# A change to a kernel

A Trainium2 kernel in raw Bass. Each change is traced through the code before it is run; then its result is given, and at the end why.

## The inputs

From the reference program:

~~~python
kernel_name = 'mk_metaformer_d1_conv_nchw768_r4_6ead0f'
~~~

The reference program's inputs, by name, type and shape:

~~~text
x: float32 [8, 192, 16, 16]
L0_conv_Wq: float32 [192, 192]
L0_conv_Wk: float32 [192, 192]
L0_conv_Wv: float32 [192, 192]
L0_conv_Wo_w: float32 [192, 192]
L0_conv_Wo_b: float32 [192]
L0_conv_rel_pos_bias: float32 [12, 225]
L0_conv_rel_coords: int32 [64, 64]
L0_ffn_Ws: float32 [192, 9]
L0_ffn_bs: float32 [9]
L0_ffn_W1: float32 [9, 192, 768]
L0_ffn_b1: float32 [9, 768]
L0_ffn_W2: float32 [9, 768, 192]
L0_ffn_b2: float32 [9, 192]
~~~

## The kernel

This version passes the check below. Parts that the changes do not touch are left out, as marked.

~~~python
from contextlib import ExitStack
import concourse.bass as bass
from concourse import mybir
F32 = mybir.dt.float32
F16 = mybir.dt.float16
I32 = mybir.dt.int32
U32 = mybir.dt.uint32
ALU = mybir.AluOpType
ACT = mybir.ActivationFunctionType
AX = mybir.AxisListType.X
B, C, IMG = 8, 192, 16
WS, NH = 8, 12
HD = C // NH
L = WS * WS
T = 128
NT = B * IMG * IMG // T
TPI = IMG * IMG // T
CH = 96
NE, FF = 9, 768
NF = FF // 128
NR = (NT * T + (NE - 1) * (T - 1)) // T
TBL = (2 * WS - 1) ** 2
TH = (TBL + 1) // 2
HG = 4
RG = HG * HD
GW = HG * L
# ... lines 27 to 29 left out
VW = HD + 1
PASSES = ((0, 0), (0, 1), (1, 0))
SF = 64.0
S_SCALE = 1.0 / float(HD) ** 0.5
LC = C - 128
TAIL = 128 - LC
HW = C + LC
XW = HW + C + TAIL
ONE = HW + C
KB = LC + 2
DRAIN = 5
DRAIN_STEP = NT + 2
LAST_TILE_STEP = NT + NR + 2
ER = 32
HI, MIX, BIAS, LO = range(4)
X_HI, X_MIX, X_LO, X_BIAS = range(4)
PACKED = ((HI, X_HI, 128), (LO, X_HI, 128), (HI, X_LO, 128), (MIX, X_MIX, 128), (BIAS, X_BIAS, KB))
def packed_transposes(pe, bank, rows, ident16):
    for block in range(4):
        mm = pe.transpose(bank[:, block, :], rows[:, block * 128:(block + 1) * 128], ident16[:, :])
    return mm
def to_windows(ap):
    return ap.rearrange("p (w i j) -> p i w j", w=2, j=WS)
# ... lines 53 to 60 stand in the diff
        def sbw(name, shape, dt):
            return whole.enter_context(nc.sbuf_tensor(name, shape, dt))
        def sem(name):
            return whole.enter_context(nc.semaphore(name))
        ident = sbw("ident", [128, 128], F32)
        ident16 = sbw("ident16", [128, 128], F16)
        ones16 = sbw("ones16", [128, 128], F16)
        w1s = sbw("w1s", [128, NE, 4, FF], F16)
        w1stage = sbw("w1stage", [128, 2, FF], F32)
        w2stage = sbw("w2stage", [128, NF, C], F32)
        b2s = sbw("b2s", [128, C], F16)
        pid = sbw("pid", [128, 1], F32)
        ohc = sbw("ohc", [128, T], F16)
        w2s = sbw("w2s", [128, NE, 2, NF, C], F16)
        x2 = sbw("x2", [128, NT, C], F32)
        xhl = sbw("xhl", [128, NT, XW], F16)
        xhT = sbw("xhT", [128, NT, 4, T], F16)
        lg = sbw("lg", [128, NT, NE], F32)
        tri = sbw("tri", [128, 128], F16)
        ltm = sbw("ltm", [128, NE, NE], F32)
        eio = sbw("eio", [128, NE], F32)
        kio = sbw("kio", [128, NT], F32)
# ... lines 83 to 90 stand in the diff
        fused(nc, stage_1, stage_2, whole)
def fused(nc, stage_1, stage_2, whole):
    block = whole.enter_context(nc.Block())
# ... lines 94 to 108 left out
    def _(dve):
        tile = stage_2["vector"](dve)
        stage_1["vector"](dve, tile)
        for n in range(DRAIN, LAST_TILE_STEP):
            tile(n)
    @block.tensor
    def _(pe):
        tile = stage_2["tensor"](pe)
        stage_1["tensor"](pe, tile)
# ... lines 118 to 126 stand in the diff
        g[n] for n in ("x", "Wo_b", "rpb", "rel", "Ws", "bs", "W1", "b1", "W2", "b2"))
    mats = [g["Wq"], g["Wk"], g["Wv"], g["Wo_w"]]
    bias_by_head, b1_rows = g["bias_by_head"], g["b1_rows"]
# ... lines 130 to 133 left out
    HP = 32
    LG = L // 4
    PR = 2 * HD
    with ExitStack() as ctx:
        def sb(name, shape, dt):
            return ctx.enter_context(nc.sbuf_tensor(name, shape, dt))
        def pb(name, cols, dt=F32):
            return g["whole"].enter_context(nc.psum_tensor(name, [128, cols], dt))
        def sem(name):
            return g["whole"].enter_context(nc.semaphore(name))
# ... lines 144 to 152 left out
        on = sb("on", [128, C], F32)
# ... lines 154 to 181 left out
        zeros = xhT[:, NT - 2:, :, :].rearrange("p t b n -> p (t b n)")[:, 0:FF]
# ... lines 183 to 214 left out
        main_loaded = [sem("main_loaded0"), sem("main_loaded1")]
        tail_loaded = [sem("tail_loaded0"), sem("tail_loaded1")]
# ... lines 217 to 223 stand in the diff
        tails_ready = sem("tails_ready")
        wt_mm = sem("wt_mm")
        wt_kept = sem("wt_kept")
        small_hi = sem("small_hi")
        small_lo = sem("small_lo")
# ... lines 229 to 282 left out
        xh_lo = sem("xh_lo")
# ... lines 284 to 324 left out
        def sync_part(sp):
# ... lines 326 to 393 left out
            sp.wait_ge(small_lo, 6)
# ... lines 395 to 400 left out
            for e in range(2, NE):
                if e + 1 < B:
# ... lines 403 to 407 left out
                else:
                    load_w2(e)
                    load_tail(e)
# ... lines 411 to 417 stand in the diff
                sp.wait_ge(main_loaded[i], 16 * loads)
                sp.wait_ge(tail_loaded[i], 16 * 2 * loads)
                sp.wait_ge(w2_loaded[i], 16 * loads)
            sp.wait_ge(first_tail_copied, 16)
            sp.wait_ge(tails_copied, 16 * (NE - 2))
        def gpsimd_part(pool):
            pool.memset(ident[:, :], 0.0).then_inc(consts0, 1)
            pool.memset(ident16[:, :], 0.0).then_inc(consts0, 1)
            pool.memset(tri[:, :], 1.0).then_inc(consts0, 1)
            pool.memset(mask8[:, :], 1.0).then_inc(consts0, 1)
            pool.memset(ltm[:, :, :], 1.0).then_inc(consts0, 1)
            pool.memset(zeros, 0.0).then_inc(consts0, 1)
            pool.memset(minus_half[:, :], -0.5).then_inc(consts0, 1)
            pool.wait_ge(consts0, 7)
            for m in (ident, ident16):
                pool.affine_select(out=m[:, :], in_=m[:, :], compare_op=ALU.not_equal, fill=1.0, base=0,
                                   pattern=[[-1, 128]], channel_multiplier=1).then_inc(consts0, 1)
            pool.affine_select(out=tri[:, :], in_=tri[:, :], compare_op=ALU.is_gt, fill=0.0, base=0,
                               pattern=[[1, 128]], channel_multiplier=-1).then_inc(consts0, 1)
            pool.affine_select(out=ltm[:, :, :], in_=ltm[:, :, :], compare_op=ALU.is_gt, fill=0.0, base=0,
                               pattern=[[1, NE], [-1, NE]], channel_multiplier=0).then_inc(consts0, 1)
            pool.affine_select(out=mask8[:, :], in_=mask8[:, :], compare_op=ALU.is_ge, fill=0.0, base=0,
                               pattern=[[-HD, 2 * HG]], channel_multiplier=1).then_inc(consts0, 1)
            pool.wait_ge(consts0, 12)
            pool.affine_select(out=mask8[:, :], in_=mask8[:, :], compare_op=ALU.is_ge, fill=0.0, base=HD - 1,
                               pattern=[[HD, 2 * HG]], channel_multiplier=-1).then_inc(consts0, 1)
            pool.wait_ge(consts0, 13)
            pool.tensor_tensor(mask[:, :], mask8[:, 0:HG], mask8[:, HG:2 * HG], ALU.add).then_inc(consts0, 1)
            pool.wait_ge(consts0, 14)
            pool.tensor_tensor(parity[:, :], mask[:, 0:2], mask[:, 2:HG], ALU.add).then_inc(consts0, 1)
            pool.iota(minus_row[:, :], [[0, 1]], base=0, channel_multiplier=-1,
                      allow_small_or_imprecise_dtypes=True).then_inc(consts0, 1)
            pool.iota(eio[:, :], [[1, NE]], base=0, channel_multiplier=0,
                      allow_small_or_imprecise_dtypes=True).then_inc(consts0, 1)
            pool.iota(kio[:, :], [[T, NT]], base=0, channel_multiplier=0,
                      allow_small_or_imprecise_dtypes=True).then_inc(consts0, 1)
            pool.iota(jio[:, :], [[1, NR]], base=0, channel_multiplier=0,
                      allow_small_or_imprecise_dtypes=True).then_inc(consts0, 1)
# ... lines 456 to 462 stand in the diff
                s = sc[:, t % SB, :].rearrange("p (h m) -> p h m", h=NH)
                pool.tensor_tensor(s, s, mx[:, t % 2, :].unsqueeze(2).to_broadcast([128, NH, L]),
                                   ALU.subtract).then_inc(s_sub, 1)
            def inverse_deviation(t, ln, eps, ready, shifted, done):
                r = rstd[:, ln, t % 2:t % 2 + 1]
                pool.wait_ge(ready, t + 1)
                pool.tensor_scalar(r, mv[:, ln, t % 2, 1:2], eps, None, ALU.add).then_inc(shifted, 1)
# ... lines 470 to 479 left out
            def xh_low(t):
                pool.wait_ge(xh_hi, t + 1)
                pool.tensor_tensor(xhl[:, t, HW:HW + C], xhf[:, :], xhl[:, t, 0:C], ALU.subtract
                                   ).then_inc(xh_lo, 1)
            def split_low(e, k):
# ... lines 485 to 488 left out
                elif k == 1:
                    pool.wait_ge(tail_hi, e + 1)
                    pool.wait_ge(s_sub, 2 * e + FIRST_SPLIT - 1)
                    mix = w1s[LC:128, e, MIX, :]
                    pool.tensor_tensor(mix, tail_stage(e)[LC:128, :], mix, ALU.subtract).then_inc(tail_lo, 1)
                    pool.wait_ge(tail_lo, e + 1)
                else:
                    r = slice((k - 2) * NF // 2, (k - 1) * NF // 2)
                    pool.wait_ge(w2_hi, 2 * e + k - 1)
                    pool.tensor_tensor(w2s[:, e, 1, r, :], w2_stage(e)[:, r, :], w2s[:, e, 0, r, :], ALU.subtract
# ... lines 499 to 506 stand in the diff
                act.dma_start(idx[i], rel.rearrange("l m -> (l m)")[i * HL * L:(i + 1) * HL * L].unsqueeze(0)
                              .to_broadcast([128, HL * L])).then_inc(idx_loaded[i], 16)
            def keep_weights():
                for m, bank in enumerate((p_qk, p_v, p_t[0], p_t[1])):
                    act.wait_ge(wt_mm, m + 1)
                    by_half = bank[0:CH, 0:2 * C].rearrange("p (k o) -> p k o", k=2)
# ... lines 513 to 515 left out
                    else:
                        act.activation(wT[:, :, m * C:(m + 1) * C] if m < 3 else woT[0:CH, :, :], by_half, ACT.Copy
# ... lines 518 to 522 left out
            def small_weights():
                act.wait_ge(small_loaded, 16 * 10)
                act.activation(ws16[:, HI:BIAS + 1, :], wsr[:, :, :], ACT.Copy, scale=SF).then_inc(small_hi, 1)
                act.activation(b2s[:, :], b2stage[:, :], ACT.Copy, scale=SF).then_inc(small_hi, 1)
# ... lines 527 to 571 left out
            def keep_attendedT(t):
# ... lines 573 to 575 left out
                act.activation(oT[0:CH, :, :], p_n[0:CH, 0:2 * T].rearrange("p (k n) -> p k n", k=2),
                               ACT.Copy).then_inc(oT_ready, 1)
            def xh_high(t):
                act.wait_ge(xh_ready, t + 1)
                act.activation(xhl[:, t, C:HW], xhf[:, 128:C], ACT.Copy)
                act.activation(xhl[:, t, 0:C], xhf[:, :], ACT.Copy).then_inc(xh_hi, 1)
            def keep_xhT(t):
                act.wait_ge(xhT_mm, t + 1)
# ... lines 584 to 590 stand in the diff
            def split_high(e, k):
                if k == 0:
                    act.wait_ge(main_loaded[e % 2], 16 * (e // 2 + 1))
# ... lines 594 to 597 left out
                    act.activation(w1s[:, e, HI, :], main_stage(e), ACT.Copy).then_inc(w1_hi, 1)
                elif k == 1:
# ... lines 600 to 602 left out
                    act.activation(w1s[:, e, MIX, :], tail_stage(e), ACT.Copy).then_inc(tail_hi, 1)
                else:
                    if k == 2:
                        act.wait_ge(w2_loaded[e % 2], 16 * (e // 2 + 1))
# ... lines 607 to 624 left out
        def vector_part(dve, tile):
# ... lines 626 to 679 left out
            def head_blocks(t):
# ... lines 681 to 684 left out
                for dst, keys in ((ka, p_qk[:, 2 * T:3 * T]), (kc, p_qk[RG:2 * RG, T:2 * T])):
                    rows = 128 if dst is ka else RG
# ... lines 687 to 761 left out
        def tensor_part(pe, tile):
            pe.wait_ge(consts, 1)
            def transpose_weights():
                pe.wait_ge(watt_loaded, 16 * 4)
                for m, bank in enumerate((p_qk, p_v, p_t[0], p_t[1])):
                    for k in range(2):
                        for r in range(2):
                            mm = pe.transpose(bank[0:CH, k * C + r * CH:k * C + (r + 1) * CH],
# ... lines 770 to 772 left out
                for k in range(2):
                    mm = pe.transpose(p_s[0:TH, k * NH:(k + 1) * NH], tab[:, k * TH:(k + 1) * TH],
                                      ident[0:NH, 0:NH])
                mm.then_inc(tab_mm, 1)
            def position_bias():
# ... lines 778 to 780 left out
                for b, bank in enumerate(BIAS_BANKS):
                    for k in range(2):
                        for a in range(2):
                            for j in range(4):
                                first = j * LG + b * LG // 2
                                mm = pe.matmul(bank[HP * j:HP * (j + 1), :], tab16[:, k, a, :],
# ... lines 787 to 794 left out
            def x_to_tokens(t):
# ... lines 796 to 798 left out
                for k in range(2):
                    cols = xin[:, b % XI, k, (t % TPI) * T:(t % TPI + 1) * T]
                    mm = pe.transpose(p_x[:, k * CH:(k + 1) * CH], cols, ident[0:CH, 0:CH])
                mm.then_inc(xT_mm, 1)
            def normed_to_channels(t):
                pe.wait_ge(xn_ready, t + 1)
                bank_read("normed_to_channels", t, P_N_READ)
                for k in range(2):
                    mm = pe.transpose(to_windows(p_n[0:CH, k * T:(k + 1) * T]), xn[:, k * CH:(k + 1) * CH],
                                      ident[:, :])
                mm.then_inc(xnT_mm, 1)
            def project(t):
# ... lines 811 to 816 left out
                for c in range(3):
                    for k in range(2):
                        mm = pe.matmul(p_qk[:, c * T:(c + 1) * T], wT[:, k, c * 128:(c + 1) * 128], xnT[:, t % 2, k, :],
# ... lines 820 to 823 left out
            def project_values(t):
# ... lines 825 to 829 left out
                for w in range(2):
                    for k in range(2):
                        for h in range(2):
                            mm = pe.matmul(p_v[h * L:(h + 1) * L, w * CH:(w + 1) * CH],
# ... lines 834 to 836 left out
            def score_pairs(t, odd, done):
                for row, chunk, keys, place in ((0, 0, ka, 0), (RG, 0, ka, 2), (0, 1, kc, 1)):
                    r = slice(row + odd * PR, row + odd * PR + PR)
                    first = place * GW + odd * 2 * L
                    for w in range(2):
                        mm = pe.matmul(p_s[w * L:(w + 1) * L, first:first + 2 * L],
# ... lines 843 to 856 left out
            def weights_to_keys(t, h):
# ... lines 858 to 860 left out
                for n in range(3):
                    pair = 3 * h + n
                    mm = pe.transpose(p_t[h][:, n * T:(n + 1) * T],
# ... lines 864 to 875 left out
            def attend(t):
# ... lines 877 to 880 left out
                for n, pair in enumerate(PAIRS):
                    for w in range(2):
                        mm = pe.matmul(p_v[w * L:(w + 1) * L, pair * 2 * VW:(pair + 1) * 2 * VW],
# ... lines 884 to 886 left out
            def attended_to_channels(t):
                pe.wait_ge(o_norm, t + 1)
                bank_read("attended_to_channels", t, P_N_READ)
                for k in range(2):
                    mm = pe.transpose(to_raster(p_n[0:CH, k * T:(k + 1) * T]), on[:, k * CH:(k + 1) * CH],
                                      ident[:, :])
                mm.then_inc(oT_mm, 1)
            def output_projection(t):
                pe.wait_ge(oT_ready, t + 1)
                bank_read("output_projection", t, P_X_READ)
                for k in range(2):
                    mm = pe.matmul(p_x[:, 0:C], oT[0:CH + 1 - k, k, :], woT[0:CH + 1 - k, k, :],
# ... lines 899 to 907 left out
            def logits(t):
                pe.wait_ge(xhT_ready, t + 1)
                bank_read("logits", t, P_X_READ)
                if t == 0:
                    pe.wait_ge(small_lo, 6)
                for n, (w, b, rows) in enumerate(PACKED):
                    mm = pe.matmul(p_x[:, 0:NE], xhT[0:rows, t, b, :], ws16[0:rows, w, :], start=(n == 0),
                                   stop=(n == len(PACKED) - 1))
                mm.then_inc(lg_mm, 1)
# ... lines 917 to 920 left out
            for step in range(STEPS):
# ... lines 922 to 926 left out
                if 0 <= step - DRAIN_STEP < DRAIN:
                    tile(step - DRAIN_STEP)
        return dict(sync=sync_part, gpsimd=gpsimd_part, scalar=scalar_part, vector=vector_part, tensor=tensor_part,
                    p_x=p_x, p_n=p_n, p_qk=p_qk, p_v=p_v, p_s=p_s, p_t=p_t, xhT_ready=xhT_ready, lg_kept=lg_kept,
# ... lines 931 to 951 stand in the diff
        return FIRST + j
    def next_routed(n):
        return TILES[n + 1][1] if n + 1 < N and TILES[n + 1][0] == "routed" else None
    def mixes(step):
        first = 3 * (step - MIX_STEP)
        if step < MIX_STEP or step > N:
            return range(0)
        return range(min(first, NT), NT if step == N else min(first + 3, NT))
    with ExitStack() as ctx:
        def sb(name, shape, dt):
            return ctx.enter_context(nc.sbuf_tensor(name, shape, dt))
        def sem(name):
            return g["whole"].enter_context(nc.semaphore(name))
        hf = sb("hf", [128, 2, 2, HF * T], F32)
        hp = sb("hp", [128, 2, 2, NF, T], F16)
        y0 = sb("y0", [128, DRAIN, C], F32)
        ex = sb("ex", [128, NT, NE], F32)
# ... lines 969 to 985 stand in the diff
        p_f = [front["p_x"], p_k]
        chain = sem("chain")
        ex_in = sem("ex_in")
# ... lines 989 to 1002 stand in the diff
        h_mm = [sem("h_mm0"), sem("h_mm1")]
        h_act = [sem("h_act0"), sem("h_act1")]
        h_hi = [sem("h_hi0"), sem("h_hi1")]
        h_lo = [sem("h_lo0"), sem("h_lo1")]
# ... lines 1007 to 1013 stand in the diff
        out_stored = [sem("out_stored0"), sem("out_stored1")]
        def gpsimd_part(pool):
            e = NE - 1
            def last_expert(half):
                c = slice(half * FF // 2, (half + 1) * FF // 2)
                r = slice(half * NF // 2, (half + 1) * NF // 2)
                pool.wait_ge(last_hi, 2 * half + 2)
                pool.tensor_tensor(w1s[:, e, LO, c], w1stage[:, HI, c], w1s[:, e, HI, c], ALU.subtract
                                   ).then_inc(last_lo, 1)
# ... lines 1023 to 1063 stand in the diff
                             ).then_inc(out_stored[b % 2], 16)
            for i in range(2):
                sp.wait_ge(out_stored[i], 16 * B // 2)
        def scalar_part(act):
            def hidden(n):
                for h in range(2):
# ... lines 1070 to 1073 left out
                    act.activation(hp[:, n % 2, 0, HF * h:HF * h + HF, :],
# ... lines 1075 to 1086 left out
            def last_expert(half):
# ... lines 1088 to 1102 left out
                act.activation(w2s[:, e, 0, r, :], w2stage[:, r, :], ACT.Copy).then_inc(last_hi, 1)
# ... lines 1104 to 1116 left out
        def vector_part(dve):
            links = [0]
            def link(ins):
                links[0] += 1
                ins.then_inc(chain, 1)
                dve.wait_ge(chain, links[0])
            def by_expert(column):
# ... lines 1124 to 1130 stand in the diff
                link(dve.tensor_tensor(lg[:, :, :], lg[:, :, :], by_expert(top), ALU.subtract))
                dve.tensor_copy(ex[:, :, :], lg[:, :, :]).then_inc(ex_in, 1)
                link(dve.tensor_scalar(cand[:, :, :], lg[:, :, :], 0.0, float(NE), ALU.is_lt, ALU.mult))
                link(dve.tensor_tensor(cand[:, :, :], cand[:, :, :], over_tiles(eio[:, :]), ALU.add))
                link(dve.tensor_reduce(expert, cand[:, :, :], AX, ALU.min))
                dve.tensor_tensor(oh[:, :, :], over_tiles(eio[:, :]), by_expert(expert), ALU.is_equal
                                  ).then_inc(oh_ready, 1)
            def probabilities():
                dve.wait_ge(ex_out, 1)
                link(dve.tensor_reduce(total, ex[:, :, :], AX, ALU.add))
                link(dve.reciprocal(total, total))
                link(dve.scalar_tensor_tensor(out=pmax[:, :], in0=expert, scalar=0.0, in1=total, op0=ALU.is_gt,
# ... lines 1143 to 1150 stand in the diff
                                       kio[:, :].unsqueeze(1).to_broadcast([128, NE, NT]), ALU.is_gt))
                link(dve.tensor_reduce(tiles, above, AX, ALU.add))
                before = big[:, 0:NE * NE].rearrange("p (e k) -> p e k", e=NE)
                link(dve.tensor_tensor(before, tiles.unsqueeze(1).to_broadcast([128, NE, NE]), ltm[:, :, :], ALU.mult))
# ... lines 1155 to 1167 stand in the diff
                link(dve.tensor_tensor(passed, end[:, 1:NE].unsqueeze(1).to_broadcast(chosen),
                                       jio[:, :].unsqueeze(2).to_broadcast(chosen), ALU.is_le))
                link(dve.tensor_reduce(ejf[:, 0, :], passed, AX, ALU.add))
                link(dve.tensor_scalar(ejf[:, 1, :], ejf[:, 0, :], 1.0, float(NE - 1), ALU.add, ALU.min))
                link(dve.tensor_copy(etile[:, :], ejf[0:1, 1, :]))
                dve.tensor_scalar(ohe[:, :], ejf[:, 1, :], pid[:, 0:1], None, ALU.is_equal).then_inc(ohe_ready, 1)
            def weights_1(j):
                if j == 0:
                    dve.wait_ge(front["b1_stored"], 16 * 2)
                    dve.wait_ge(front["w1_hi"], NE - 1)
                    dve.wait_ge(front["w1_lo"], NE - 1)
                    dve.wait_ge(front["tail_lo"], NE - 1)
                    dve.wait_ge(front["first_tail_copied"], 16)
                    dve.wait_ge(front["tails_copied"], 16 * (NE - 2))
                    dve.wait_ge(front["w2_hi"], 2 * (NE - 1))
                    dve.wait_ge(front["w2_lo"], 2 * (NE - 1))
# ... lines 1184 to 1186 left out
                if j >= 2:
                    dve.wait_ge(h_mm[1], routed_at(j - 2) + 1)
# ... lines 1189 to 1194 left out
            def hidden_lo(n):
                for h in range(2):
# ... lines 1197 to 1199 left out
                    dve.tensor_tensor(hp[:, n % 2, 1, HF * h:HF * h + HF, :],
                                      hf[:, n % 2, h, :].rearrange("p (f t) -> p f t", f=HF),
                                      hp[:, n % 2, 0, HF * h:HF * h + HF, :], ALU.subtract).then_inc(h_lo[h], 1)
            def keep_y(n):
                kind, i = TILES[n]
                dve.wait_ge(y_mm, n + 1)
                if n < DRAIN:
                    dve.tensor_copy(y0[:, n, :], p_y[n % 2][:, 0:C]).then_inc(y_kept, 1)
                elif kind == "common":
                    dve.scalar_tensor_tensor(out=x2[:, i, :], in0=p_y[n % 2][:, 0:C], scalar=omp[:, i:i + 1],
                                             in1=x2[:, i, :], op0=ALU.mult, op1=ALU.add).then_inc(y_kept, 1)
                else:
                    if i >= YB:
                        dve.wait_ge(y_stored[i % YB], 16 * (i // YB))
                    dve.tensor_scalar(yo[:, i % YB, :], p_y[n % 2][:, 0:C], 1.0 / SF, None, ALU.mult
                                      ).then_inc(y_kept, 1)
            def add_early(t):
                if t == 0:
                    dve.wait_ge(y_kept, DRAIN)
# ... lines 1219 to 1247 stand in the diff
                    add_early(n - DRAIN - 2)
                if j is not None:
# ... lines 1250 to 1253 left out
        def tensor_part(pe):
            def hidden(n):
                kind, i = TILES[n]
# ... lines 1257 to 1259 left out
                elif n == 1:
                    for h in range(2):
                        pe.wait_ge(front["pT_kept"][h], NT)
                else:
                    pe.wait_ge(front["s_biased"], NT)
                    pe.wait_ge(front["b1_stored"], 16 * 2)
                    pe.wait_ge(front["w1_lo"], 1)
                    pe.wait_ge(front["tail_lo"], 1)
                    pe.wait_ge(front["first_tail_copied"], 16)
                    pe.wait_ge(front["w2_lo"], 2)
                if kind == "common":
                    pe.wait_ge(front["xhT_ready"], i + 1)
                    w, xT = w1s[:, 0, :, :], xhT[:, i, :, :]
                else:
                    pe.wait_ge(w1_copied, i + 1)
                    pe.wait_ge(tok_loaded[i % YB], 16 * (i // YB + 1))
                    w, xT = w1d[:, i % 2, :, :], tokT[:, i % YB, :, :]
                for f in range(NF):
                    for m, (a, b, rows) in enumerate(PACKED):
                        mm = pe.matmul(p_h[n % 2][f // HF][:, (f % HF) * T:(f % HF + 1) * T],
                                       w[0:rows, a, f * 128:(f + 1) * 128], xT[0:rows, b, :],
# ... lines 1281 to 1288 stand in the diff
                    pe.wait_ge(y_kept, n - 1)
                elif n == 1:
                    pe.wait_ge(front["o_norm"], NT)
                else:
                    pe.wait_ge(front["q_kept"], NT)
                    pe.wait_ge(front["kbd_ready"], NT)
                    pe.wait_ge(front["ohc_ready"], 1)
                if kind == "common":
                    w, chosen = w2s[:, 0, :, :, :], ohc[:, :]
# ... lines 1298 to 1304 left out
                for f in range(NF):
                    if f % HF == 0:
                        pe.wait_ge(h_lo[f // HF], n + 1)
                    for m, (a, b) in enumerate(PASSES):
                        mm = pe.matmul(y, hp[:, n % 2, a, f, :], w[:, b, f, :], start=False,
                                       stop=(f == NF - 1 and m == 2))
                mm.then_inc(y_mm, 1)
            def ranks():
                pe.wait_ge(oh_ready, 1)
                flat = oh[:, :, :].rearrange("p t e -> p (t e)")
                pe.matmul(p_k[:, 0:NT * NE], tri[:, :], flat, start=True, stop=False, skip_group_check=True)
                for d in range(1, NT):
                    pe.matmul(p_k[:, d * NE:NT * NE], ones16[:, :], flat[:, 0:(NT - d) * NE], start=False,
                              stop=(d == NT - 1), skip_group_check=True)
# ... lines 1319 to 1324 stand in the diff
                    pe.wait_ge(fin_kept, t - 1)
                for k in range(2):
                    mm = pe.transpose(p_f[t % 2][0:CH, k * T:(k + 1) * T], fin[:, t % FB, k * CH:(k + 1) * CH],
                                      ident[:, :])
                mm.then_inc(fin_mm, 1)
            def tile(n):
# ... lines 1331 to 1333 left out
                if n < N:
                    for t in results[:2]:
                        result_to_channels(t)
# ... lines 1337 to 1342 stand in the diff
        return dict(sync=sync_part, gpsimd=gpsimd_part, scalar=scalar_part, vector=vector_part, tensor=tensor_part)
_INS = ['x', 'L0_conv_Wq', 'L0_conv_Wk', 'L0_conv_Wv', 'L0_conv_Wo_w', 'L0_conv_Wo_b', 'L0_conv_rel_pos_bias',
        'L0_conv_rel_coords', 'L0_ffn_Ws', 'L0_ffn_bs', 'L0_ffn_W1', 'L0_ffn_b1', 'L0_ffn_W2', 'L0_ffn_b2']
_OUTS = [((B, C, IMG, IMG), 'float32')]
# ... lines 1347 to 1364 left out
~~~

## The check

Each version is built for the chip and then run in the instruction-level simulator with its race detector on. The run must end, and the outputs must be finite and agree with the reference within bounds. A version can fail by a data race, a semaphore race, a deadlock, NaN or inf, wrong values, a read of memory that it has not written, or a refusal by the build. The simulator fills memory that was never written with NaN and refuses most reads of bytes that still belong to an earlier tile.

## Change 1, to the kernel above

~~~diff
--- before.py
+++ after.py
@@ -53,8 +53,9 @@
 def to_raster(ap):
     return ap.rearrange("p (i w j) -> p w i j", w=2, j=WS)
 def build(nc, x, Wq, Wk, Wv, Wo_w, Wo_b, rpb, rel, Ws, bs, W1, b1, W2, b2, out):
-    xs = nc.dram_tensor("sorted_tokens", ((NR + NT) * T, XW), F16, kind="Internal").ap()
-    ys = nc.dram_tensor("sorted_outputs", (NR * T, C), F32, kind="Internal").ap()
+    xt = nc.dram_tensor("token_rows", (NT * T, XW), F16, kind="Internal").ap()
+    xs = nc.dram_tensor("sorted_rows", (NR * T, XW), F16, kind="Internal").ap()
+    ys = nc.dram_tensor("token_outputs", ((NT + NR) * T, C), F32, kind="Internal").ap()
     b1_rows = nc.dram_tensor("b1_rows", (2, NE, FF), F16, kind="Internal").ap()
     bias_by_head = nc.dram_tensor("bias_by_head", (NH, L, L), F32, kind="Internal").ap()
     with ExitStack() as whole:
@@ -83,8 +84,11 @@
         jio = sbw("jio", [128, NR], F32)
         pmax = sbw("pmax", [128, NT], F32)
         omp = sbw("omp", [128, NT], F32)
-        slot = sbw("slot", [128, NT], U32)
-        row = sbw("row", [128, NT], U32)
+        lane = sbw("lane", [128, T], F32)
+        token1 = sbw("token1", [128, NT], F32)
+        spare = sbw("spare", [128, NR], F32)
+        source = sbw("source", [128, NR], U32)
+        target = sbw("target", [128, NR], U32)
         etile = sbw("etile", [1, NR], I32)
         stage_1 = attention(nc, locals())
         stage_2 = experts(nc, locals(), stage_1)
@@ -118,9 +122,10 @@
         for n in range(DRAIN, LAST_TILE_STEP):
             tile(n)
 def attention(nc, g):
-    (ident, ident16, ones16, w1s, w2s,  x2, xhl, xhT, lg, tri, ltm, eio, kio, jio, xs) = (
+    (ident, ident16, ones16, w1s, w2s,  x2, xhl, xhT, lg, tri, ltm, eio, kio, jio, xt, ys) = (
         g[n] for n in ("ident", "ident16", "ones16", "w1s", "w2s", "x2", "xhl", "xhT",
-                       "lg", "tri", "ltm", "eio", "kio", "jio", "xs"))
+                       "lg", "tri", "ltm", "eio", "kio", "jio", "xt", "ys"))
+    lane, token1, spare = g["lane"], g["token1"], g["spare"]
     ohc = g["ohc"]
     b2s, pid, w1stage, w2stage = (g[n] for n in ("b2s", "pid", "w1stage", "w2stage"))
     x, Wo_b, rpb, rel, Ws, bs, W1, b1, W2, b2 = (
@@ -217,7 +222,8 @@
         w2_loaded = [sem("w2_loaded0"), sem("w2_loaded1")]
         first_tail_copied = sem("first_tail_copied")
         tails_copied = sem("tails_copied")
-        xs_zeroed = sem("xs_zeroed")
+        ys_zeroed = sem("ys_zeroed")
+        rows_stored = [sem(f"rows_stored{i}") for i in range(2)]
         consts0 = sem("consts0")
         consts = sem("consts")
         dve_consts = sem("dve_consts")
@@ -411,7 +417,12 @@
                     load_main(e)
                 copy_tail(e - 2)
             copy_tail(NE - 2)
-            sp.wait_ge(xs_zeroed, 16)
+            for i, (a, b) in enumerate(((0, NT - 4), (NT - 4, NT))):
+                sp.wait_ge(xh_lo, b)
+                sp.wait_ge(tails_ready, 2)
+                sp.dma_start(xt[a * T:b * T, :].rearrange("(t p) c -> p t c", p=T), xhl[:, a:b, :]
+                             ).then_inc(rows_stored[i], 16)
+            sp.wait_ge(ys_zeroed, 16)
             sp.wait_ge(b1_stored, 16 * 2)
             for i in range(2):
                 loads = len(range(i, NE, 2))
@@ -456,7 +467,13 @@
             pool.iota(pid[:, :], [[0, 1]], base=0, channel_multiplier=1,
                       allow_small_or_imprecise_dtypes=True).then_inc(consts0, 1)
             pool.memset(ltm[:, :, 0:1], 0.0).then_inc(consts0, 1)
-            pool.wait_ge(consts0, 20)
+            pool.iota(lane[:, :], [[1, T]], base=0, channel_multiplier=0,
+                      allow_small_or_imprecise_dtypes=True).then_inc(consts0, 1)
+            pool.iota(token1[:, :], [[T, NT]], base=1, channel_multiplier=1,
+                      allow_small_or_imprecise_dtypes=True).then_inc(consts0, 1)
+            pool.iota(spare[:, :], [[T, NR]], base=NT * T + 1, channel_multiplier=1,
+                      allow_small_or_imprecise_dtypes=True).then_inc(consts0, 1)
+            pool.wait_ge(consts0, 23)
             pool.memset(ones16[:, :], 1.0).then_inc(consts, 1)
             def softmax_shift(t):
                 pool.wait_ge(s_max, t + 1)
@@ -499,8 +516,9 @@
                                        ).then_inc(w2_lo, 1)
             for step in range(STEPS):
                 if step == 4:
-                    pool.dma_start(xs[0:NR * T, :].rearrange("(j p) c -> p j c", p=T),
-                                   zeros[:, 0:XW].unsqueeze(1).to_broadcast([128, NR, XW])).then_inc(xs_zeroed, 16)
+                    pool.dma_start(ys[0:NT * T, :].rearrange("(t p) c -> p t c", p=T),
+                                   zeros[:, 0:2 * C].bitcast(F32).unsqueeze(1).to_broadcast([128, NT, C])
+                                   ).then_inc(ys_zeroed, 16)
                 stages(step, POOL_PROGRAM, (rstd_1, softmax_shift, rstd_2, xh_low), split_low)
         def scalar_part(act, tile):
             for i in range(2):
@@ -584,7 +602,7 @@
                 if t == B1_TILE:
                     act.wait_ge(b1_stored, 16 * 2)
                 if t == NT - 2:
-                    act.wait_ge(xs_zeroed, 16)
+                    act.wait_ge(ys_zeroed, 16)
                     act.wait_ge(w1_zeroed, 16)
                 act.activation(xhT[:, t, :, :], p_n[:, 0:2 * T].bitcast(F16).rearrange("p (b n) -> p b n", b=4),
                                ACT.Copy).then_inc(xhT_ready, 1)
@@ -931,21 +949,24 @@
                     w1_hi=w1_hi, w1_lo=w1_lo, tail_lo=tail_lo, w2_hi=w2_hi, w2_lo=w2_lo,
                     first_tail_copied=first_tail_copied, tails_copied=tails_copied, tail_loaded=tail_loaded, b1_stored=b1_stored, ohc_ready=ohc_ready,
                     s_biased=s_biased, pT_kept=pT_kept, o_norm=o_norm, q_kept=q_kept, kbd_ready=kbd_ready,
-                    main_loaded=main_loaded, w2_loaded=w2_loaded, xh_lo=xh_lo, small_lo=small_lo)
+                    main_loaded=main_loaded, w2_loaded=w2_loaded, xh_lo=xh_lo, small_lo=small_lo, consts=consts,
+                    rows_stored=rows_stored, ys_zeroed=ys_zeroed)
 def experts(nc, g, front):
-    (ident, ident16, ones16, w1s, w2s,  x2, xhl, xhT, lg, tri, ltm, eio, kio, jio, pmax, omp, slot, etile, xs,
+    (ident, ident16, ones16, w1s, w2s,  x2, xhl, xhT, lg, tri, ltm, eio, kio, jio, pmax, omp, etile, xs,
      ys, out) = (
         g[n] for n in ("ident", "ident16", "ones16", "w1s", "w2s", "x2", "xhl", "xhT",
-                       "lg", "tri", "ltm", "eio", "kio", "jio", "pmax", "omp", "slot", "etile", "xs", "ys", "out"))
+                       "lg", "tri", "ltm", "eio", "kio", "jio", "pmax", "omp", "etile", "xs", "ys", "out"))
     ohc = g["ohc"]
-    b2s, pid, w1stage, w2stage, row = (g[n] for n in ("b2s", "pid", "w1stage", "w2stage", "row"))
+    b2s, pid, w1stage, w2stage, xt = (g[n] for n in ("b2s", "pid", "w1stage", "w2stage", "xt"))
+    lane, token1, spare, source, target = (g[n] for n in ("lane", "token1", "spare", "source", "target"))
     HF = NF // 2
-    YB, GB, FB = 4, 7, 4
-    FIRST = DRAIN + 6
+    YB, RB, FB = 4, 6, 4
+    AHEAD = 5
+    FIRST = DRAIN + 8
     TILES = ([("common", t) for t in range(FIRST)] + [("routed", j) for j in range(NR)]
              + [("common", t) for t in range(FIRST, NT)])
     N = len(TILES)
-    MIX_STEP = FIRST + NR + 3
+    MIX_STEP = FIRST + NR + 2
     def common_at(t):
         return t if t < FIRST else t + NR
     def routed_at(j):
@@ -969,17 +990,25 @@
         cand = sb("cand", [128, NT, NE], F32)
         oh = sb("oh", [128, NT, NE], F16)
         big = sb("big", [128, NE * NR], F32)
-        r16 = sb("r16", [128, 4, NT], F32)
+        r16 = sb("r16", [128, 8, NT], F32)
+        own_lane = r16[:, 4, :]
         cnt = sb("cnt", [128, 4, NE], F32)
         ejf = sb("ejf", [128, 2, NR], F32)
         w1d = sb("w1d", [128, 2, 4, FF], F16)
         w2d = sb("w2d", [128, 2, 2, NF, C], F16)
         ohe = sb("ohe", [128, NR], F16)
+        unused = [w1d[:, i, :, :].rearrange("p b f -> p (b f)") for i in range(2)]
+        at_lane = unused[0][:, 0:NT * T].rearrange("p (t n) -> p t n", t=NT)
+        in_tile = unused[1][:, 0:2 * NT * NR].bitcast(F32).rearrange("p (t j) -> p t j", t=NT)
+        carried = unused[1][:, 2 * NT * NR:3 * NT * NR].rearrange("p (t j) -> p t j", t=NT)
         tokT = sb("tokT", [128, YB, 4, T], F16)
         yo = sb("yo", [128, YB, C], F32)
-        sel = w1stage[:, :, :].rearrange("p b f -> p (b f)")[:, 0:GB * C].rearrange("p (g c) -> p g c", g=GB)
+        sel = xhl[:, :, :].rearrange("p t c -> p (t c)").bitcast(F32)[:, 0:NT * C].rearrange("p (t c) -> p t c", t=NT)
+        rows = sb("rows", [128, RB, XW], F16)
+        padding = sb("padding", [128, NR], F32)
         fin = w2stage[:, 0:FB, :]
-        outc = sb("outc", [CH, 2, 2, IMG * IMG], F32)
+        outc = w1stage[0:CH, :, :].rearrange("p b f -> p (b f)")[:, 0:4 * IMG * IMG].rearrange(
+            "p (b k n) -> p b k n", b=2, k=2)
         p_h = [[front["p_s"][:, 0:512], front["p_s"][:, 512:1024]], front["p_t"]]
         p_y = [front["p_qk"], front["p_v"]]
         p_k = front["p_n"]
@@ -989,14 +1018,19 @@
         ex_out = sem("ex_out")
         oh_ready = sem("oh_ready")
         rank_mm = sem("rank_mm")
-        slots_ready = sem("slots_ready")
-        rows_ready = sem("rows_ready")
+        lanes_ready = sem("lanes_ready")
+        at_lane_ready = sem("at_lane_ready")
+        carried_ready = sem("carried_ready")
+        tokens_mm = sem("tokens_mm")
+        source_ready = sem("source_ready")
+        target_ready = sem("target_ready")
         ohe_ready = sem("ohe_ready")
         last_scaled = sem("last_scaled")
         last_hi = sem("last_hi")
         last_lo = sem("last_lo")
         y0_added = sem("y0_added")
-        scattered = sem("scattered")
+        gathered = [sem(f"gathered{i}") for i in range(RB)]
+        sorted_stored = [sem(f"sorted_stored{i}") for i in range(RB)]
         tok_loaded = [sem(f"tok_loaded{i}") for i in range(YB)]
         w1_copied = sem("w1_copied")
         w2_copied = sem("w2_copied")
@@ -1007,7 +1041,7 @@
         y_mm = sem("y_mm")
         y_kept = sem("y_kept")
         y_stored = [sem(f"y_stored{i}") for i in range(YB)]
-        gathered = [sem(f"gathered{i}") for i in range(GB)]
+        sel_loaded = [sem(f"sel_loaded{b}") for b in range(B)]
         mixed = sem("mixed")
         fin_mm = sem("fin_mm")
         fin_kept = sem("fin_kept")
@@ -1023,41 +1057,55 @@
                 pool.tensor_tensor(w2s[:, e, 1, r, :], w2stage[:, r, :], w2s[:, e, 0, r, :], ALU.subtract
                                    ).then_inc(last_lo, 1)
                 pool.wait_ge(last_lo, 3 * half + 2)
-                if half == 1:
-                    pool.wait_ge(scattered, 16 * NT)
                 mix = w1s[LC:128, e, MIX, c]
                 pool.tensor_tensor(mix, w1stage[LC:128, MIX, c], mix, ALU.subtract).then_inc(last_lo, 1)
                 pool.wait_ge(last_lo, 3 * half + 3)
+            def gather(j):
+                if j >= RB:
+                    pool.wait_ge(sorted_stored[j % RB], 16 * (j // RB))
+                pool.indirect_dma_start(out=rows[:, j % RB, :], out_offset=None, in_=xt,
+                                        in_offset=bass.IndirectOffsetOnAxis(ap=source[:, j:j + 1], axis=0)
+                                        ).then_inc(gathered[j % RB], 16)
+            def scatter(j):
+                pool.wait_ge(y_kept, routed_at(j) + 1)
+                pool.indirect_dma_start(out=ys, out_offset=bass.IndirectOffsetOnAxis(ap=target[:, j:j + 1], axis=0),
+                                        in_=yo[:, j % YB, :], in_offset=None).then_inc(y_stored[j % YB], 16)
             last_expert(0)
-            pool.wait_ge(slots_ready, 1)
-            for t in range(NT):
-                pool.indirect_dma_start(out=xs, out_offset=bass.IndirectOffsetOnAxis(ap=slot[:, t:t + 1], axis=0),
-                                        in_=xhl[:, t, :], in_offset=None
-                                        ).then_inc(scattered, 16)
+            pool.wait_ge(lanes_ready, 1)
+            wide = [128, NT, T]
+            pool.tensor_tensor(at_lane[:, :, :], lane[:, :].unsqueeze(1).to_broadcast(wide),
+                               own_lane.unsqueeze(2).to_broadcast(wide), ALU.is_equal).then_inc(at_lane_ready, 1)
             last_expert(1)
-            for i in range(YB):
-                pool.wait_ge(y_stored[i], 16 * len(range(i, NR, YB)))
-            pool.wait_ge(rows_ready, 1)
-            for t in range(NT):
-                if t >= GB:
-                    pool.wait_ge(mixed, t - GB + 1)
-                pool.indirect_dma_start(out=sel[:, t % GB, :], out_offset=None, in_=ys,
-                                        in_offset=bass.IndirectOffsetOnAxis(ap=row[:, t:t + 1], axis=0)
-                                        ).then_inc(gathered[t % GB], 16)
+            for i in range(2):
+                pool.wait_ge(front["rows_stored"][i], 16)
+            pool.wait_ge(source_ready, 1)
+            for j in range(AHEAD):
+                gather(j)
+            pool.wait_ge(front["ys_zeroed"], 16)
+            pool.wait_ge(target_ready, 1)
+            for j in range(NR):
+                if j + AHEAD < NR:
+                    gather(j + AHEAD)
+                scatter(j)
         def sync_part(sp):
+            def sort_rows(j):
+                sp.wait_ge(gathered[j % RB], 16 * (j // RB + 1))
+                sp.dma_start(xs[j * T:(j + 1) * T, :], rows[:, j % RB, :]).then_inc(sorted_stored[j % RB], 16)
             def load(j):
+                sp.wait_ge(sorted_stored[j % RB], 16 * (j // RB + 1))
                 if j >= YB:
                     sp.wait_ge(h_mm[1], routed_at(j - YB) + 1)
                 sp.dma_start(tokT[:, j % YB, :, :], xs[j * T:(j + 1) * T, :], transpose=True
                              ).then_inc(tok_loaded[j % YB], 16)
-            sp.wait_ge(scattered, 16 * NT)
-            for j in range(YB):
+            for j in range(NR):
+                sort_rows(j)
                 load(j)
-            for j in range(NR):
-                if j + YB < NR:
-                    load(j + YB)
-                sp.wait_ge(y_kept, routed_at(j) + 1)
-                sp.dma_start(ys[j * T:(j + 1) * T, :], yo[:, j % YB, :]).then_inc(y_stored[j % YB], 16)
+            for i in range(YB):
+                sp.wait_ge(y_stored[i], 16 * len(range(i, NR, YB)))
+            for b in range(B):
+                sp.dma_start(sel[:, TPI * b:TPI * (b + 1), :],
+                             ys[TPI * b * T:TPI * (b + 1) * T, :].rearrange("(t p) c -> p t c", p=T)
+                             ).then_inc(sel_loaded[b], 16)
             for b in range(B):
                 sp.wait_ge(fin_kept, TPI * (b + 1))
                 sp.dma_start(out[b].rearrange("(k c) i j -> c k (i j)", k=2), outc[:, b % 2, :, :]
@@ -1124,7 +1172,7 @@
                 return column.unsqueeze(2).to_broadcast([128, NT, NE])
             def over_tiles(row):
                 return row.unsqueeze(1).to_broadcast([128, NT, NE])
-            top, total, expert, slotf = (r16[:, i, :] for i in range(4))
+            top, total, expert, rank, place, own_first, own_tile = (r16[:, i, :] for i in (0, 1, 2, 3, 5, 6, 7))
             def choose_experts():
                 dve.wait_ge(front["lg_kept"], NT)
                 link(dve.tensor_reduce(top, lg[:, :, :], AX, ALU.max))
@@ -1143,8 +1191,13 @@
                                               op1=ALU.mult))
                 link(dve.tensor_scalar(omp[:, :], pmax[:, :], -1.0 / SF, 1.0 / SF, ALU.mult, ALU.add))
             count, tiles, first, end = (cnt[:, i, :] for i in range(4))
-            def slots():
+            def own_lanes():
                 dve.wait_ge(rank_mm, 1)
+                link(dve.tensor_tensor(cand[:, :, :], p_k[:, 0:NT * NE].rearrange("p (t e) -> p t e", e=NE),
+                                       oh[:, :, :], ALU.mult))
+                link(dve.tensor_reduce(rank, cand[:, :, :], AX, ALU.add))
+                dve.tensor_scalar(own_lane, rank, float(T), None, ALU.mod).then_inc(lanes_ready, 1)
+            def first_tiles():
                 link(dve.tensor_copy(count, p_f[0][:, 0:NE]))
                 above = big[:, 0:NE * NT].rearrange("p (e k) -> p e k", e=NE)
                 link(dve.tensor_tensor(above, count.unsqueeze(2).to_broadcast([128, NE, NT]),
@@ -1155,13 +1208,27 @@
                 link(dve.tensor_reduce(first, before, AX, ALU.add))
                 link(dve.tensor_tensor(end, first, tiles, ALU.add))
                 link(dve.memset(first[:, 0:1], float(NR)))
-                link(dve.tensor_scalar(first, first, float(T), None, ALU.mult))
-                link(dve.tensor_tensor(cand[:, :, :], p_k[:, 0:NT * NE].rearrange("p (t e) -> p t e", e=NE),
-                                       over_tiles(first), ALU.add))
-                link(dve.tensor_tensor(cand[:, :, :], cand[:, :, :], oh[:, :, :], ALU.mult))
-                link(dve.tensor_reduce(slotf, cand[:, :, :], AX, ALU.add))
-                dve.tensor_copy(slot[:, :], slotf).then_inc(slots_ready, 1)
-                dve.tensor_scalar(row[:, :], slotf, float(NR * T - 1), None, ALU.min).then_inc(rows_ready, 1)
+            def own_tiles():
+                dve.wait_ge(lanes_ready, 1)
+                link(dve.tensor_tensor(cand[:, :, :], over_tiles(first), oh[:, :, :], ALU.mult))
+                link(dve.tensor_reduce(own_first, cand[:, :, :], AX, ALU.add))
+                link(dve.tensor_tensor(place, rank, own_lane, ALU.subtract))
+                link(dve.scalar_tensor_tensor(out=own_tile, in0=place, scalar=1.0 / T, in1=own_first,
+                                              op0=ALU.mult, op1=ALU.add))
+            def carry_tokens():
+                table = [128, NT, NR]
+                link(dve.tensor_tensor(in_tile[:, :, :], jio[:, :].unsqueeze(1).to_broadcast(table),
+                                       own_tile.unsqueeze(2).to_broadcast(table), ALU.is_equal))
+                dve.tensor_tensor(carried[:, :, :], in_tile[:, :, :], token1[:, :].unsqueeze(2).to_broadcast(table),
+                                  ALU.mult).then_inc(carried_ready, 1)
+            def token_numbers():
+                dve.wait_ge(tokens_mm, 1)
+                found = p_f[0][:, 0:NR]
+                dve.tensor_scalar(source[:, :], found, 1.0, 0.0, ALU.subtract, ALU.max).then_inc(source_ready, 1)
+                link(dve.scalar_tensor_tensor(out=padding[:, :], in0=found, scalar=0.0, in1=spare[:, :],
+                                              op0=ALU.is_equal, op1=ALU.mult))
+                dve.scalar_tensor_tensor(out=target[:, :], in0=found, scalar=-1.0, in1=padding[:, :],
+                                         op0=ALU.add, op1=ALU.add).then_inc(target_ready, 1)
             def tile_experts():
                 chosen = [128, NR, NE - 1]
                 passed = big[:, 0:NR * (NE - 1)].rearrange("p (j e) -> p j e", e=NE - 1)
@@ -1219,29 +1286,36 @@
                 dve.scalar_tensor_tensor(out=x2[:, t, :], in0=y0[:, t, :], scalar=omp[:, t:t + 1],
                                          in1=x2[:, t, :], op0=ALU.mult, op1=ALU.add).then_inc(y0_added, 1)
             def mix(t):
-                dve.wait_ge(gathered[t % GB], 16 * (t // GB + 1))
+                dve.wait_ge(sel_loaded[t // TPI], 16)
                 if t < DRAIN:
                     dve.wait_ge(y0_added, t + 1)
                 dve.wait_ge(y_kept, common_at(t) + 1)
                 if t >= FB:
                     dve.wait_ge(fin_mm, t - FB + 1)
-                dve.scalar_tensor_tensor(out=fin[:, t % FB, :], in0=sel[:, t % GB, :], scalar=pmax[:, t:t + 1],
+                dve.scalar_tensor_tensor(out=fin[:, t % FB, :], in0=sel[:, t, :], scalar=pmax[:, t:t + 1],
                                          in1=x2[:, t, :], op0=ALU.mult, op1=ALU.add).then_inc(mixed, 1)
             def tile(n):
                 if n == DRAIN:
                     choose_experts()
+                if n == DRAIN + 1:
                     probabilities()
+                    own_lanes()
+                if n == DRAIN + 2:
+                    first_tiles()
+                if n == DRAIN + 3:
+                    own_tiles()
+                    carry_tokens()
+                if n == DRAIN + 4:
+                    token_numbers()
+                if n == DRAIN + 5:
+                    tile_experts()
                 if n > N:
                     return
                 j = next_routed(n)
                 if j is not None:
                     e = weights_1(j)
-                if n == DRAIN:
-                    slots()
                 if n < N:
                     hidden_lo(n)
-                if n == DRAIN + 1:
-                    tile_experts()
                 if n >= 1:
                     keep_y(n - 1)
                 if 0 <= n - DRAIN - 2 < DRAIN:
@@ -1281,8 +1355,6 @@
                                        start=(m == 0), stop=(m == len(PACKED) - 1))
                     if f % HF == HF - 1:
                         mm.then_inc(h_mm[f // HF], 1)
-                    if n == DRAIN and f == HF - 1:
-                        ranks()
             def outputs(n):
                 kind, i = TILES[n]
                 if n >= 2:
@@ -1319,6 +1391,12 @@
                 for t in range(NT):
                     mm = pe.matmul(p_f[0][:, 0:NE], ones16[:, :], oh[:, t, :], start=(t == 0), stop=(t == NT - 1))
                 mm.then_inc(rank_mm, 1)
+            def tokens_of_places():
+                pe.wait_ge(at_lane_ready, 1)
+                pe.wait_ge(carried_ready, 1)
+                for t in range(NT):
+                    mm = pe.matmul(p_f[0][:, 0:NR], at_lane[:, t, :], carried[:, t, :], start=(t == 0), stop=(t == NT - 1))
+                mm.then_inc(tokens_mm, 1)
             def result_to_channels(t):
                 pe.wait_ge(mixed, t + 1)
                 if t >= 2:
@@ -1337,6 +1415,10 @@
                     results = results[2:]
                 if 1 <= n <= N:
                     outputs(n - 1)
+                if n == DRAIN:
+                    ranks()
+                if n == DRAIN + 3:
+                    tokens_of_places()
                 for t in results:
                     result_to_channels(t)
             return tile
~~~

### Trace

1. The hunks, in order.
- DRAM: `xt` (2048 rows), `xs` (23·128 rows) and `ys` (39·128 rows) replace the old `xs`/`ys`.
- Whole-kernel SBUF: `lane`, `token1`, `spare`, `source`, `target` added; `slot`, `row` removed.
- Attention: argument names; semaphores `ys_zeroed`, `rows_stored[2]`; SP stores `xhl` to `xt`; three iotas, and the `consts0` wait goes 20 to 23; pool zeroes `ys`; ACT waits `ys_zeroed`.
- Experts: FIRST 11 to 13, MIX_STEP to 38, RB=6, AHEAD=5; `r16` has 8 rows; tables laid in `w1d`; `sel` laid in `xhl`; `outc` laid in `w1stage`; `rows`, `padding` added; semaphores renamed.
- Pool: scatter to `xs` becomes `at_lane`, gather from `xt`, scatter to `ys`. SP: `sort_rows`, transposing `load`, eight `sel` loads.
- DVE: routing split over tiles 5 to 10. PE: `ranks` after `outputs`, and `tokens_of_places` at n=8.

2. Sizes. NT=16, NR=3064//128=23, XW=256+192+64=512, N=39. Whole-kernel tensors printed, in bytes per partition: constants 1024, w1s 55296, w1stage 6144, w2stage 4608, b2s/pid/ohc 644, w2s 41472, x2 12288, xhl 16384, xhT 16384, lg/tri/ltm/eio/kio/jio/pmax/omp 1476, new five plus etile 944. The sum is 156664. Experts: hf+hp 12288, y0 3840, ex+cand 1152, oh 288, big 828, r16 512, cnt+ejf 328, w1d 12288, w2d 9216, ohe 46, tokT 4096, yo 3072, rows 6144, padding 92, which is 54190. The total is 210854. The Trainium skill's SBUF page leaves about 208 KiB per partition, so about 2,000 bytes remain for padding. The attention side grows only by the 724 whole-kernel bytes; its own total cannot be formed because lines are left out.

3. `consts0`. Seven memsets, five selects (12), 13, 14, parity 15, four iotas 19, pid 20, ltm memset 21, then lane 22, token1 23, spare 24. Is waiting for 23 one short? The old wait was also one short, at 20 of 21. `lane` is the 22nd and pool reads it itself. `spare` is read by DVE at tile 9, after `consts`, raised by the later ones16 memset, has passed through PE's `wait_ge(consts, 1)` and `lg_kept`. Pool is a FIFO engine, but its cores are not mutually ordered within consecutive instructions. Each core nevertheless does its share of `spare` before its share of ones16, and ones16 completes only when all cores finish, so `spare` has landed.

4. `xt` store. `sp.wait_ge(xh_lo, b)` with b=12 then 16; each `xh_low` waited for `xh_hi`, so ACT's and pool's columns are complete. The tail columns rest on `tails_ready` reaching 2, whose increments are left out. These waits follow every weight load on SP, so no load sits behind them.

5. `ys` zeroing. `zeros[:, 0:384]` as fp32 is 192 columns, matching C, and covers rows 0 to 2047. ACT waits `ys_zeroed` before `keep_xhT(14)` overwrites the source. Pool waits it before any scatter, so both hazards close.

6. Routing arithmetic. `rank` is exact; `own_lane` = rank mod 128; `own_tile` = (rank−lane)/128 + first. For expert 0, first is 23, so `jio` (0..22) never matches and it carries nothing. `token1` reaches 15·128+1+127=2048, still exact in fp16. The matmul sums at most one nonzero per (lane, tile). `source` = max(found−1, 0); `target` = found−1, or for padding 2048+128j+p, at most 4991 of 4992 rows. Targets are unique, as the DMA page demands for a scatter.

7. DVE order. `probabilities` now runs at tile 6. Is `omp` late? The first use is `keep_y(5)`, later in that same tile 6, and the last `link` has waited. `own_tiles` waits `lanes_ready` before reading `own_lane`; `carried` follows a linked `in_tile`. `found` has one PSUM input per instruction, which is legal.

8. PSUM. `ranks` writes p_n and p_x after `oh_ready`, which follows `lg_kept` = 16. `tokens_of_places` overwrites p_x; PE waits `carried_ready` from DVE tile 8, while `count` was copied at tile 7. `token_numbers` reads after `tokens_mm`. No bank is shared in flight.

9. Tables in `w1d`. at_lane needs 2048 of 3072 fp16; in_tile takes 736 and carried 368 of slot 1. `weights_1(0)` comes at n=12, and DVE waited `tokens_mm` at n=9, so PE has finished both. Does the early write hit attention memory laid at the same address? Pool's own splits precede it in its stream. DVE's in_tile write follows `lg_kept`, hence `xh_lo` 16. The last split waits `s_sub` at 14+FIRST_SPLIT−1, which cannot exceed 16, a count that pool reaches before the later stage `xh_low(15)`; `POOL_PROGRAM` itself is left out, so this is likely rather than proved.

10. Circular waits. PE n=8 needs `at_lane_ready`, pool needs `lanes_ready` (DVE tile 6) and `last_expert(0)`, which needs `last_hi` = 2 from ACT. The tile where ACT calls it is left out; it must have been early enough for routed weights at n=10 before. DVE tile 6 needs `rank_mm`, issued after `outputs(4)`, which on DVE needs nothing later than `hidden_lo(4)`. DVE tile 9 needs `tokens_mm`, behind `outputs(7)`, satisfied by tile 7. No cycle is visible.

11. Rings. gather(0..4) go first; loop j=0 gathers 5, then scatters 0. Loop j=1 gathers 6, waiting `sorted_stored[0]` ≥ 16. Middle: j=10 gathers 15, waiting `sorted_stored[3]` ≥ 32, from row 9. SP gets there after `load(8)`, which waits for routed 4's `h_mm`; pool has already seen `y_kept` of routed 9. Last: j=17 gathers 22, waiting slot 4 ≥ 48. Hidden of routed i needs gather(i), which sits behind scatter(i−6) only. `yo` slots are reused after `y_stored`, so each semaphore has one outstanding DMA.

12. `sort_rows` then `load`: SP waits `sorted_stored` before the transpose reads `xs`. All transposes shown issue from SP. `load(4)` waits for routed 0's `h_mm[1]`; in-order matmuls free tokT.

13. `sel` over `xhl`: 3072 of 4096 fp32. SP waits all `y_stored` first (6,6,6,5 scatters); those scatters follow pool's `rows_stored` waits, so the `xt` reads have finished. DVE waits `sel_loaded[t // 2]`, one DMA each. `outc` takes 1024 of 1536 fp32 in w1stage; ACT writes it after `mixed`, which follows pool's `last_expert(1)` through the scatters.

14. SP's removed `scattered` wait kept the old loads of `xs` behind the scatters; SP now waits `sorted_stored` before each load. Mixing at 38 takes t=0..2, and at 39 takes 3..15. `fin` waits `fin_mm` t−3, and PE serves them in the same order after `outputs(38)`.

15. Weighing. No certain fault was found. The open points are the table writes into `w1d` ahead of the `weights_1` waits (a race), the ACT call position (a hang), and `ALU.mod` on DVE plus the tight space (a refusal). The riskiest new access is `at_lane`/`carried` in `w1d`; its later reuse is closed by `dve.wait_ge(tokens_mm, 1)`. The forecast is a pass.

Verdict before the run: it passes the check (chance of passing: 73 in 100).

### Result

The version was refused by the build.

~~~text
AssertionError: tensor_tensor on nc.gpsimd: is_equal with in0 dt.float32, in1 dt.float32 and out dt.float16 has no Pool-engine datapath: with a floating-point out the Pool engine runs only pow, or add, subtract and mult on floating-point inputs (neuron-cc: NCC_IBIR766 "the Pool engine only supports pow/add/subtract/mult for float TensorTensor", or NCC_IXCG966 / NCC_IXCG083 when in0 is a 32- or 64-bit integer); use nc.vector.tensor_tensor
  line 95, in build: fused(nc, stage_1, stage_2, whole)
  line 102, in fused: @block.gpsimd
  line 105, in _: stage_2["gpsimd"](pool)
  line 1076, in gpsimd_part: pool.tensor_tensor(at_lane[:, :, :], lane[:, :].unsqueeze(1).to_broadcast(wide),
~~~

## Trying a fix

The build refuses the Pool `tensor_tensor` that writes `at_lane`: `lane` and `own_lane` are float32, the output is float16, and `ALU.is_equal` is outside the pow, add, subtract and mult that Pool runs there. Change 1 added that line. The other printed Pool `tensor_tensor` calls use only add or subtract; the comparisons for `in_tile` and `padding` are already on DVE.

The repair can compute the comparison on DVE after `lanes_ready` and must still raise `at_lane_ready` for PE. `carry_tokens` suits: `own_tiles` has just waited for `lanes_ready`. Moving the write loses Pool's program order after its own weight splits, whose staging is defined in lines left out. As a precaution DVE therefore also waits on `w1_lo`, `tail_lo`, `w2_lo` and the tail copies, at the counts of `weights_1(0)`.

~~~diff
--- before.py
+++ after.py
@@ -1072,8 +1072,4 @@
                                         in_=yo[:, j % YB, :], in_offset=None).then_inc(y_stored[j % YB], 16)
             last_expert(0)
-            pool.wait_ge(lanes_ready, 1)
-            wide = [128, NT, T]
-            pool.tensor_tensor(at_lane[:, :, :], lane[:, :].unsqueeze(1).to_broadcast(wide),
-                               own_lane.unsqueeze(2).to_broadcast(wide), ALU.is_equal).then_inc(at_lane_ready, 1)
             last_expert(1)
             for i in range(2):
@@ -1217,4 +1213,12 @@
                                               op0=ALU.mult, op1=ALU.add))
             def carry_tokens():
+                dve.wait_ge(front["w1_lo"], NE - 1)
+                dve.wait_ge(front["tail_lo"], NE - 1)
+                dve.wait_ge(front["w2_lo"], 2 * (NE - 1))
+                dve.wait_ge(front["first_tail_copied"], 16)
+                dve.wait_ge(front["tails_copied"], 16 * (NE - 2))
+                wide = [128, NT, T]
+                dve.tensor_tensor(at_lane[:, :, :], lane[:, :].unsqueeze(1).to_broadcast(wide),
+                                  own_lane.unsqueeze(2).to_broadcast(wide), ALU.is_equal).then_inc(at_lane_ready, 1)
                 table = [128, NT, NR]
                 link(dve.tensor_tensor(in_tile[:, :, :], jio[:, :].unsqueeze(1).to_broadcast(table),
~~~

DVE already runs `is_equal` from float32 to float16 for `oh`, so this refusal should go. PE waits `at_lane_ready` and `carried_ready` at n=8, both now from DVE tile 8, which needs nothing from `tokens_of_places`. The five waits rest on attention work alone, so a hang is unlikely, and no space is added. The refusal may have hidden others: `ALU.mod`, the tight SBUF total, or a race over the reused tables. A pass is more likely than not. Chance of passing: 70 in 100.

The patched version was refused by the build.

~~~text
DOES NOT COMPILE: (TensorScalarPtr: I-2644)Source Kernel "kernel:"File "kernel.py",line 1195 [INTERNAL_ERROR] [NCC_IXCG864] ISA check failed
 6# 0x00005621D0F8C59B in bin/walrus_driver
[cut]
~~~

### A second try, on top of the first

The first fault is gone: the message no longer concerns Pool's comparison. It had hidden a second refusal, which step 15 named: `ALU.mod` on DVE. The code generator's ISA check, NCC_IXCG864, rejects a `TensorScalarPtr` at kernel.py line 1195; the rest of the message is cut. Change 1 puts the `ALU.mod` instruction of `own_lanes` at line 1199, and the first patch removed four lines above it, which gives 1195. No other printed line uses `ALU.mod`.

The repair must supply rank mod 128 from operations already in use. With rank = 128k + r, rank/128 − 127/256 lies within 127/256 of k. Adding 12582912 rounds it to a whole number when stored as fp32, subtracting restores k, and rank − 128k is the lane. `place` is free scratch until `own_tiles`.

~~~diff
--- before.py
+++ after.py
@@ -1193,5 +1193,9 @@
                                        oh[:, :, :], ALU.mult))
                 link(dve.tensor_reduce(rank, cand[:, :, :], AX, ALU.add))
-                dve.tensor_scalar(own_lane, rank, float(T), None, ALU.mod).then_inc(lanes_ready, 1)
+                link(dve.tensor_scalar(place, rank, 1.0 / T, (1.0 - T) / (2.0 * T), ALU.mult, ALU.add))
+                link(dve.tensor_scalar(place, place, 12582912.0, None, ALU.add))
+                link(dve.tensor_scalar(place, place, 12582912.0, None, ALU.subtract))
+                dve.scalar_tensor_tensor(out=own_lane, in0=place, scalar=-float(T), in1=rank, op0=ALU.mult,
+                                         op1=ALU.add).then_inc(lanes_ready, 1)
             def first_tiles():
                 link(dve.tensor_copy(count, p_f[0][:, 0:NE]))
~~~

Ranks are whole numbers from 0 to 2047, so the scaled value is exact in fp32 and never a tie; rounding gives k for every rank. Each step is linked, so the rounded sum is stored before the subtraction reads it. The operations all occur elsewhere on DVE and no space is added. The remaining risk is another hidden fault: the uint32 output of `target`'s `scalar_tensor_tensor`, or a race over the tables in `w1d`. A pass is likelier than a failure. Chance of passing: 73 in 100.

The patched version passed the check.

The pass confirms both repairs: DVE builds the comparison, and the lane arithmetic gives right values in the simulator; the patched version was not run on a chip. The patch cures both refusals but gives up Pool's share of the table work. The five added waits answer a guess about left-out staging, and no run tested them alone. The lines that would show whether those waits are needed are not printed.

## Why change 1 failed

Two rules decide the case. The first message states one, and the other is read from the line that the second message gives. With a floating-point output, a Pool `tensor_tensor` has no datapath for a comparison such as `is_equal`. The second, which the first refusal hid, is that the code generator's ISA check does not accept `ALU.mod` in this `dve.tensor_scalar`. That message does not name the operation; the pass after that one instruction was replaced bears the reading out.

Before the change neither arose. The printed Pool `tensor_tensor` calls added or subtracted, Pool's comparisons were in `affine_select`, and the slot of a token came from adds and multiplies without a remainder.

On a chip. The build refuses this version, so no program exists and nothing reaches a chip.

The trace in hindsight. No step tested whether the new Pool instruction was legal. Step 1 listed it, step 9 counted its elements ("at_lane needs 2048 of 3072 fp16") and step 10 placed it in the wait chain; all three took its operation for granted. The printed code gave the warning: the operation was new to Pool's `tensor_tensor`, while the kernel's own `is_equal` for `oh` and `ohe` ran on `dve`.

Step 15 did name `ALU.mod` on DVE as a possible refusal, and the second run bore that out, although step 6 had used the remainder without a doubt and the forecast was still a pass. The space it also doubted was enough.

The race on `w1d` did not appear in the patched version, but its five added waits leave open whether the original order would have sufficed. The hang tied to ACT's call position was not put to the test either: PE's wait for `at_lane_ready` no longer passes through Pool's `last_expert(0)`.

To carry over. When a change puts a `tensor_tensor` on Pool, write down its ALU operation with both input dtypes and the output dtype: for a floating-point output the builder accepts only pow, or add, subtract and mult on floating-point inputs. A comparison such as `is_equal` into an F16 tile is refused there. Treat an ALU operation that the kernel has not yet used on an engine, such as `ALU.mod` on DVE, as a possible refusal of its own.
